# A change to a kernel

A Trainium2 kernel in raw Bass. Each change is traced through the code before it is run; then its result is given, and at the end why.

## The inputs

The reference program's inputs, by name, type and shape:

~~~text
x: float32 [2048, 128]
adj: int32 [2048, 2048]
L0_gnn_W: float32 [128, 128]
L0_gnn_b_W: float32 [128]
L0_gnn_a_vec: float32 [256]
L0_gnn_b_a: float32 [1]
L0_ffn_Wr: float32 [128, 64]
L0_ffn_br: float32 [64]
L0_ffn_W1: float32 [64, 128, 256]
L0_ffn_b1: float32 [64, 256]
L0_ffn_W2: float32 [64, 256, 128]
L0_ffn_b2: float32 [64, 128]
~~~

## The kernel

This version passes the check below. Parts that the changes do not touch are left out, as marked.

~~~python
from contextlib import ExitStack
import concourse.bass as bass
from concourse import mybir
def build(nc, x, adj, weights, biases, w1b, w2, b2, out):
    F32, BF16, I32, U32 = mybir.dt.float32, mybir.dt.bfloat16, mybir.dt.int32, mybir.dt.uint32
    ALU, ACT = mybir.AluOpType, mybir.ActivationFunctionType
    AX = mybir.AxisListType
    P = 128
    N, D = x.shape
    T = N // P
    E = b2.shape[0]
    HID = w2.shape[2] * P
    HB = HID // P
    TOPK = 2
    GRP = 4
    START = [0, 4, 8, 11, 14, T]
    NG = len(START) - 1
    SIZE = [START[q + 1] - START[q] for q in range(NG)]
    SLOT = [0, GRP, 0, 3, 6]
    COUNTED = 3
    CB = 4
    W1W = HID + HB
    ROW = D + 2
    ID_COL, GATE_COL = D, D + 1
    MAX_TILES = TOPK * N // P + E - 1
    U = 8
    UW = 4
    TILES = -(-MAX_TILES // U) * U
    assert TILES <= P and TILES % (2 * U) == 0
    EPS = 1e-5
    SLOPE = 0.2
    PENALTY = -(2.0 ** 53)
    SKIP = 1 << 20
    LOWEST = -3.0e38
    ctx = ExitStack()
    with ctx:
        def sb(name, shape, dt=F32):
            return ctx.enter_context(nc.sbuf_tensor(name, shape, dt))
        def sem(name):
            return ctx.enter_context(nc.semaphore(name))
        table = nc.dram_tensor("table", (E * N, ROW), F32, kind="Internal").ap()
        result = nc.dram_tensor("result", (TOPK * N, D), F32, kind="Internal").ap()
        arena = sb("arena", [P, 12 * N + 2 * T])
        def carver(at):
            def carve(width, *dims):
                view = arena[:, at[0]:at[0] + width]
                at[0] += width
                return view
            return carve
        carve = carver([0])
# ... lines 51 to 57 left out
        carve = carver([0])
        w1a = carve(E * W1W).rearrange("p (e w) -> p e w", e=E)
        rows_in = carve(U * ROW).rearrange("p (u w) -> p u w", u=U)
        xgT = carve(U * P).rearrange("p (u i) -> p u i", u=U)
        hT = carve(U * HB * P).rearrange("p (u b i) -> p u b i", u=U, b=HB)
        ys = carve(U * D).rearrange("p (u d) -> p u d", u=U)
        w1s = carve(UW * W1W).rearrange("p (u w) -> p u w", u=UW)
        t_rep = carve(3 * P).rearrange("p (k i) -> p k i", k=3)
        etab = carve(2 * P).bitcast(I32).rearrange("p (k i) -> p k i", k=2)
        skip = carve(P)
        crow, strow, tg, t_hot = (carve(E) for _ in range(4))
        t_junk = carve(2 * E).rearrange("p (k e) -> p k e", k=2)
        combT = arena[0:E, 2 * N:3 * N]
        zl = arena[:, 0:2 * N].rearrange("p (k t d) -> p k t d", k=TOPK, t=T)
# ... lines 72 to 74 left out
        w2s = sb("w2s", [P, E, HB, D])
        store_row = sb("store_row", [P, U], I32)
        rows_out = sb("rows_out", [P, T, TOPK, ROW])
        x2T = sb("x2T", [P, GRP * P])
        a2rep, bwrep, a2w = (x2T[:, k * P:(k + 1) * P] for k in range(3))
        ident = sb("ident", [P, P])
        before = sb("before", [P, P], BF16)
        upto = sb("upto", [P, P], BF16)
        ones = sb("ones", [P, P], BF16)
        iota_e = sb("iota_e", [P, E])
        iota_i = sb("iota_i", [P, E], I32)
        pidx_i = sb("pidx_i", [P, 1], I32)
        pidx = sb("pidx", [P, 1])
# ... lines 88 to 112 left out
        both = sb("both", [P, 2 * GRP, E], BF16)
# ... lines 114 to 125 left out
        comb = sb("comb", [P, T, E])
        fill = comb[:, :, :].rearrange("p t e -> p (t e)")[:, 0:ROW]
        ci = sb("ci", [E, 1], I32)
        ci2 = sb("ci2", [E, 1], I32)
        ntf = sb("ntf", [E, 1])
        ntrep = sb("ntrep", [E, P], BF16)
        t_e = sb("t_e", [P, 1])
        t_c = sb("t_c", [P, 1])
        t_s = sb("t_s", [P, 1])
        t_k = sb("t_k", [P, 1])
        t_last = sb("t_last", [P, 1])
        t_start = sb("t_start", [P, 1])
        t_ec = sb("t_ec", [P, 1])
        t_vals = sb("t_vals", [P, 3])
        bank = [ctx.enter_context(nc.psum_tensor(f"bank{i}", [P, 512], F32)) for i in range(8)]
        OB, M0, M1 = bank[4:6], bank[6], bank[7]
        d_x = [sem(f"d_x{i}") for i in range(4)]
        d_small = sem("d_small")
        d_w2 = sem("d_w2")
        d_adj = [sem(f"d_adj{i}") for i in range(4)]
        d_fill = sem("d_fill")
        d_put = sem("d_put")
        s_const = sem("s_const")
        s_pool = sem("s_pool")
        s_fill = sem("s_fill")
# ... lines 151 to 169 left out
        s_lk = sem("s_lk")
        s_pt = sem("s_pt")
        s_ea = sem("s_ea")
        s_o = sem("s_o")
# ... lines 174 to 198 left out
        s_tp = sem("s_tp")
        s_tt = sem("s_tt")
        s_tab = sem("s_tab")
        e_r = [sem(f"e_r{i}") for i in range(U)]
        e_put = [sem(f"e_put{i}") for i in range(U)]
        e_xt = sem("e_xt")
        e_xts = sem("e_xts")
        e_h = sem("e_h")
        e_ha = sem("e_ha")
        e_hb = sem("e_hb")
        e_y = sem("e_y")
        e_ys = sem("e_ys")
        e_id = sem("e_id")
# ... lines 212 to 215 left out
        d_w1 = sem("d_w1")
        s_nm2 = sem("s_nm2")
        e_wc = sem("e_wc")
        block = ctx.enter_context(nc.Block())
        def xp(u):
            return bank[u % 2][:, 0:P]
        def hp(u, b):
            return bank[2 + 2 * b + u % 2][:, 0:P]
        def yp(u):
            return bank[6 + u % 2][:, 0:D]
        def kept(q):
            return slice(SLOT[q], SLOT[q] + SIZE[q])
        def low(t):
            return low_r[:, t % 2, :]
        def numbers(engine, name):
            return [engine.alloc_register(f"{name}{u}") for u in range(U)]
        @block.sync
        def _(sp):
            xt = x.rearrange("(t p) d -> p t d", p=P)
            for c in range(4):
                sp.dma_start(xs[:, 4 * c:4 * c + 4, :], xt[:, 4 * c:4 * c + 4, :]).then_inc(d_x[c], 16)
            FILLS = 8
            padded = table.rearrange("(e n) w -> n e w", e=E)[0:P, :, :]
            for t in range(4, T):
                sp.wait_ge(s_lk, t - 3)
                if 4 <= t < 4 + FILLS:
                    e0, ne = (t - 4) * (E // FILLS), E // FILLS
                    if t == 4:
                        sp.wait_ge(s_fill, 3)
                    sp.dma_start(padded[:, e0:e0 + ne, :],
                                 fill.rearrange("p (e w) -> p e w", e=1).to_broadcast([P, ne, ROW])).then_inc(d_fill, 16)
                if t >= 12:
                    e0, ne = (t - 12) * (E // 4), E // 4
                    sp.dma_start(w2s[:, e0:e0 + ne, :, :], w2[:, e0:e0 + ne, :, :]).then_inc(d_w2, 16)
            CH = 8
            for c in range(E // CH):
                last = (c + 1) * CH * W1W
                if last <= 4 * N:
                    sp.wait_ge(s_lk, T)
                elif last <= 7 * N:
                    sp.wait_ge(s_pt, 4 * T)
                else:
                    sp.wait_ge(s_o, T)
                sp.dma_start(w1a[:, c * CH:(c + 1) * CH, :], w1b[:, c * CH:(c + 1) * CH, :]).then_inc(d_w1, 16)
            sp.wait_ge(s_tab, 3)
            first_row = numbers(sp, "first_row")
            sp.wait_ge(d_put, 16 * TOPK * T)
            sp.load(first_row, etab[0:1, 1, 0:U])
            for u in range(U):
                r = sp.snap(first_row[u], min_val=0, max_val=E * N - P)
                sp.dma_start(rows_in[:, u, :], table[bass.ds(r, P), :]).then_inc(e_r[u], 16)
            with sp.Fori(1, TILES // U) as i:
                sp.load(first_row, etab[0:1, 1, bass.ds(i * U, U)])
                for u in range(U):
                    r = sp.snap(first_row[u], min_val=0, max_val=E * N - P)
                    sp.wait_ge(e_ys, i * U + (u + 1 - U))
                    sp.wait_ge(e_id, i * U + (u + 1 - U))
                    sp.dma_start(rows_in[:, u, :], table[bass.ds(r, P), :]).then_inc(e_r[u], 16)
            for u in range(U):
                sp.wait_ge(e_put[u], 16 * (TILES // U))
            zt = result.rearrange("(k t p) d -> p k t d", k=TOPK, p=P)
            for c in range(4):
                for k in range(TOPK):
                    sp.dma_start(zl[:, k, 4 * c:4 * c + 4, :], zt[:, k, 4 * c:4 * c + 4, :]).then_inc(d_z[c], 16)
            ot = out.rearrange("(t p) d -> p t d", p=P)
            for c in range(4):
                sp.wait_ge(s_f2, c + 1)
                sp.dma_start(ot[:, 4 * c:4 * c + 4, :], xs[:, 4 * c:4 * c + 4, :]).then_inc(d_out, 16)
            sp.wait_ge(d_out, 64)
        @block.gpsimd
        def _(pool):
            def link(ins, n=[0]):
                n[0] += 1
                ins.then_inc(s_pl, 1)
                pool.wait_ge(s_pl, n[0])
            def load(t):
                if t >= 4:
                    pool.wait_ge(s_pen, t - 3)
                pool.dma_start(adj_r[:, t % 4, :], adj[t * P:(t + 1) * P, :]).then_inc(d_adj[t % 4], 16)
# ... lines 295 to 298 left out
            pool.memset(fill, 0.0).then_inc(s_fill, 1)
            pool.wait_ge(s_fill, 1)
            pool.memset(fill[:, ID_COL:ID_COL + 1].bitcast(I32), SKIP).then_inc(s_fill, 2)
# ... lines 302 to 307 left out
            pool.iota(iota_i[:, :], pattern=[[1, E]], base=0, channel_multiplier=0)
            pool.iota(ids[:, :, :], pattern=[[P, T], [N, TOPK]], base=0, channel_multiplier=1)
            link(pool.iota(pidx_i[:, :], pattern=[[1, 1]], base=0, channel_multiplier=1))
            pool.tensor_copy(iota_e[:, :], iota_i[:, :])
# ... lines 312 to 333 left out
            def place(q, t):
                pool.wait_ge(s_pos, q + 1)
                for k in range(TOPK):
                    pool.indirect_dma_start(table[:, :], bass.IndirectOffsetOnAxis(pos[:, t, k:k + 1], 0),
                                            rows_out[:, t, k, :], None).then_inc(d_put, 16)
            def combine(q):
                n = SIZE[q]
                if q >= 1:
                    pool.wait_ge(s_comb, q)
                for k in range(TOPK):
                    ins = pool.tensor_tensor(cm[:, k, 0:n, :], hot[:, k, kept(q), :],
                                             gate[:, k, kept(q)].rearrange("p (g e) -> p g e", e=1).to_broadcast([P, n, E]), ALU.mult)
                link(ins)
                pool.tensor_tensor(comb[:, START[q]:START[q + 1], :], cm[:, 0, 0:n, :], cm[:, 1, 0:n, :], ALU.add).then_inc(s_comb, 1)
            load(4)
            for s in range(T + 7):
# ... lines 350 to 353 left out
                if s == START[1] + 6:
                    pool.wait_ge(d_fill, 16 * 8)
# ... lines 356 to 364 left out
            for q in range(2, NG):
                combine(q)
            limit = pool.alloc_register("last_result_row")
            pool.reg_mov(limit, TOPK * N - 1)
            def store(u):
                pool.indirect_dma_start(result[:, :], bass.IndirectOffsetOnAxis(store_row[:, u:u + 1], 0),
                                        ys[:, u, :], None, bounds_check=limit, oob_is_err=False).then_inc(e_put[u], 16)
            rounds = 2
            for n in range(rounds * U):
                pool.wait_ge(e_ys, n + 1)
                pool.wait_ge(e_id, n + 1)
                store(n % U)
            tile = pool.alloc_register("tiles_stored")
            pool.reg_mov(tile, rounds * U + 1)
            with pool.Fori(1, TILES // (rounds * U)) as i:
                for n in range(rounds * U):
                    pool.wait_ge(e_ys, tile)
                    pool.wait_ge(e_id, tile)
                    pool.reg_add(tile, tile, 1)
                    store(n % U)
        @block.scalar
        def _(act):
# ... lines 387 to 438 left out
            def relu(u, n):
                act.wait_ge(e_h, n)
                act.activation(hT[:, u, 0, :], hp(u, 0), ACT.Relu, bias=w1s[:, u % UW, HID:HID + 1]).then_inc(e_ha, 1)
            def weigh(u, n, stored=None):
                act.wait_ge(e_y, n)
                if stored is not None:
                    act.wait_ge(e_put[u], stored)
                act.activation(ys[:, u, :], yp(u), ACT.Copy, scale=rows_in[:, u, GATE_COL:GATE_COL + 1]).then_inc(e_ys, 1)
            relu(0, 1)
            for u in range(U):
                relu((u + 1) % U, u + 2)
                weigh(u, u + 1)
            with act.Fori(1, TILES // U - 1) as i:
                for u in range(U):
                    relu((u + 1) % U, i * U + (u + 2))
                    weigh(u, i * U + (u + 1), i * 16)
            for u in range(U):
                if u < U - 1:
                    relu(u + 1, TILES - U + u + 2)
                weigh(u, TILES - U + u + 1, 16 * (TILES // U - 1))
# ... lines 459 to 462 left out
        def _(dve):
            chain = [0]
            def link(ins):
                chain[0] += 1
                ins.then_inc(s_dve, 1)
                dve.wait_ge(s_dve, chain[0])
# ... lines 469 to 605 left out
            dve.wait_ge(s_tp, 1)
            link(dve.tensor_scalar(ci[:, :], M0[0:E, 0:1], float(P - 1), None, ALU.add))
            dve.tensor_copy(crow[:, :], M0[:, E:2 * E])
            link(dve.tensor_scalar(ci2[:, :], ci[:, :], P.bit_length() - 1, None, ALU.arith_shift_right))
            link(dve.tensor_copy(ntf[:, :], ci2[:, :]))
            dve.tensor_copy(ntrep[:, :], ntf[:, :].to_broadcast([E, P])).then_inc(s_tt, 1)
            dve.wait_ge(s_tp, 2)
            link(dve.tensor_copy(strow[:, :], M0[:, 3 * E:4 * E]))
            link(dve.tensor_scalar(tg[:, :], M0[:, 2 * E:3 * E], pidx[:, :], None, ALU.is_le))
            link(dve.tensor_reduce(t_e[:, :], tg[:, :], AX.X, ALU.add))
            link(dve.tensor_scalar(t_hot[:, :], iota_e[:, :], t_e[:, :], None, ALU.is_equal))
            dve.tensor_tensor(t_junk[:, 0, :], t_hot[:, :], crow[:, :], ALU.mult)
            link(dve.tensor_tensor(t_junk[:, 1, :], t_hot[:, :], strow[:, :], ALU.mult))
            dve.tensor_reduce(t_c[:, :], t_junk[:, 0, :], AX.X, ALU.add)
            link(dve.tensor_reduce(t_s[:, :], t_junk[:, 1, :], AX.X, ALU.add))
            dve.tensor_scalar(t_last[:, :], t_c[:, :], float(-P), 0.0, ALU.add, ALU.max)
            link(dve.tensor_tensor(t_k[:, :], pidx[:, :], t_s[:, :], ALU.subtract))
            link(dve.tensor_scalar(t_k[:, :], t_k[:, :], float(P), None, ALU.mult))
            dve.tensor_scalar(t_ec[:, :], t_e[:, :], float(E - 1), None, ALU.min)
            link(dve.tensor_tensor(t_start[:, :], t_k[:, :], t_last[:, :], ALU.min))
            dve.tensor_copy(t_vals[:, 0:1], t_ec[:, :])
            dve.scalar_tensor_tensor(t_vals[:, 1:2], t_ec[:, :], float(N), t_start[:, :], ALU.mult, ALU.add)
            link(dve.tensor_tensor(t_vals[:, 2:3], t_k[:, :], t_start[:, :], ALU.subtract))
            dve.tensor_copy(t_rep[:, :, :], t_vals[:, :].rearrange("p (k o) -> p k o", o=1).to_broadcast([P, 3, P])).then_inc(s_tt, 1)
            dve.wait_ge(s_tp, 3)
            dve.tensor_copy(etab[:, :, :], M0[:, 0:2 * P].rearrange("p (k o) -> p k o", k=2)).then_inc(s_tab, 1)
            dve.tensor_scalar(skip[:, :], M0[:, 2 * P:3 * P], pidx[:, :], float(SKIP), ALU.is_gt, ALU.mult).then_inc(s_tab, 2)
            def take(u, n, t, e, stored=None):
                dve.wait_ge(e_xt, n)
                dve.tensor_copy(xgT[:, u, :], xp(u)).then_inc(e_xts, 1)
                e = dve.snap(e, min_val=0, max_val=E - 1)
                dve.tensor_copy(w1s[:, u % UW, :], w1a[:, bass.ds(e, 1), :].rearrange("p e w -> p (e w)")).then_inc(e_wc, 1)
                if stored is not None:
                    dve.wait_ge(e_put[u], stored)
                dve.tensor_tensor(store_row[:, u:u + 1], rows_in[:, u, ID_COL:ID_COL + 1].bitcast(I32), skip[:, t],
                                  ALU.add).then_inc(e_id, 1)
            def relu(u, n):
                dve.wait_ge(e_h, n)
                dve.tensor_scalar(hT[:, u, 1, :], hp(u, 1), w1s[:, u % UW, HID + 1:HID + 2], 0.0, ALU.add, ALU.max).then_inc(e_hb, 1)
            dve.wait_ge(s_tab, 3)
            dve.wait_ge(d_w1, 16 * (E // 8))
            expert = numbers(dve, "expert")
            dve.load(expert, etab[0:1, 0, 0:U])
            for u in range(U):
                take(u, u + 1, slice(u, u + 1), expert[u])
                if u:
                    relu(u - 1, u)
            with dve.Fori(1, TILES // U) as i:
                dve.load(expert, etab[0:1, 0, bass.ds(i * U, U)])
                for u in range(U):
                    take(u, i * U + (u + 1), bass.ds(i * U + u, 1), expert[u], i * 16)
                    relu((u - 1) % U, i * U + u)
            relu(U - 1, TILES)
# ... lines 659 to 669 left out
        def _(pe):
# ... lines 671 to 767 left out
            for n, c in enumerate(total):
                pe.matmul(M0[0:E, 0:1], c, ones[:, 0:1], start=(n == 0), stop=(n == len(total) - 1))
            for n, c in enumerate(total):
                ins = pe.matmul(M0[:, E:2 * E], ones[:, :], c, start=(n == 0), stop=(n == len(total) - 1))
            ins.then_inc(s_tp, 1)
            pe.wait_ge(s_tt, 1)
            pe.matmul(M0[:, 2 * E:3 * E], ntrep[:, :], upto[0:E, 0:E], start=True, stop=True)
            pe.matmul(M0[:, 3 * E:4 * E], ntrep[:, :], before[0:E, 0:E], start=True, stop=True).then_inc(s_tp, 1)
            pe.wait_ge(s_tt, 2)
            for k in range(3):
                ins = pe.matmul(M0[:, P * k:P * k + P], t_rep[:, k, :], ident[:, :], start=True, stop=True)
            ins.then_inc(s_tp, 1)
            def take(u, w):
                pe.wait_ge(e_r[u], w)
                pe.transpose(xp(u), rows_in[:, u, 0:D], ident[:, :]).then_inc(e_xt, 1)
            def up(u, n):
                pe.wait_ge(e_wc, n)
                for b in range(HB):
                    ins = pe.matmul(hp(u, b), w1s[:, u % UW, P * b:P * b + P], xgT[:, u, :], start=True, stop=True)
                ins.then_inc(e_h, 1)
            def down(u, n, e):
                e = pe.snap(e, min_val=0, max_val=E - 1)
                pe.wait_ge(e_ha, n)
                pe.wait_ge(e_hb, n)
                for b in range(HB):
                    ins = pe.matmul(yp(u), hT[:, u, b, :], w2s[:, bass.ds(e, 1), b, :].rearrange("p e d -> p (e d)"),
                                    start=(b == 0), stop=(b == HB - 1))
                ins.then_inc(e_y, 1)
            pe.wait_ge(d_w2, 16 * 4)
            pe.wait_ge(s_tab, 3)
            expert = numbers(pe, "expert")
            take(0, 16)
            take(1, 16)
            up(0, 1)
            more = numbers(pe, "expert_of_second_round")
            pe.load(expert, etab[0:1, 0, 0:U])
            for u in range(U):
                take((u + 2) % U, 16 if u + 2 < U else 32)
                up((u + 1) % U, u + 2)
                down(u, u + 1, expert[u])
            with pe.Fori(0, (TILES // U - 2) // 2) as i:
                pe.load(expert, etab[0:1, 0, bass.ds(i * 2 * U + U, U)])
                for n in range(2 * U):
                    if n == U:
                        pe.load(more, etab[0:1, 0, bass.ds(i * 2 * U + 2 * U, U)])
                    take((n + 2) % U, i * 32 + (32 + 16 * ((n + 2) // U)))
                    up((n + 1) % U, i * 2 * U + (U + n + 2))
                    down(n % U, i * 2 * U + (U + n + 1), expert[n] if n < U else more[n - U])
            pe.load(expert, etab[0:1, 0, TILES - U:TILES])
            for u in range(U):
                if u + 2 < U:
                    take(u + 2, 16 * (TILES // U))
                if u + 1 < U:
                    up(u + 1, TILES - U + u + 2)
                down(u, TILES - U + u + 1, expert[u])
            pe.wait_ge(e_ys, TILES)
# ... lines 824 to 834 left out
def kernel(**inputs):
# ... lines 836 to 853 left out
    aps = [nc.dram_tensor(f"in_{k}", v.shape, mybir.dt.from_np(v.dtype), kind="ExternalInput").ap() for k, v in arrays.items()]
    out = nc.dram_tensor("out", a["x"].shape, mybir.dt.float32, kind="ExternalOutput").ap()
# ... lines 856 to 859 left out
~~~

## The check

Each version is built for the chip and then run in the instruction-level simulator with its race detector on. The run must end, and the outputs must be finite and agree with the reference within bounds. A version can fail by a data race, a semaphore race, a deadlock, NaN or inf, wrong values, a read of memory that it has not written, or a refusal by the build. The simulator fills memory that was never written with NaN and refuses most reads of bytes that still belong to an earlier tile.

## Change 1, to the kernel above

~~~diff
--- before.py
+++ after.py
@@ -22,15 +22,15 @@
     W1W = HID + HB
     ROW = D + 2
     ID_COL, GATE_COL = D, D + 1
-    MAX_TILES = TOPK * N // P + E - 1
-    U = 8
-    UW = 4
-    TILES = -(-MAX_TILES // U) * U
-    assert TILES <= P and TILES % (2 * U) == 0
+    NB = TOPK * N // P
+    LAST = E - 1
+    PAIRS = NB + LAST
+    UH, UY, UW, UG = 4, 3, 8, 8
+    CHUNKS = [0, 8, 24, 40, 56, 72, 88, PAIRS]
+    assert PAIRS <= P
     EPS = 1e-5
     SLOPE = 0.2
     PENALTY = -(2.0 ** 53)
-    SKIP = 1 << 20
     LOWEST = -3.0e38
     ctx = ExitStack()
     with ctx:
@@ -56,24 +56,29 @@
         h = carve(T * (D + 2)).rearrange("p (t d) -> p t d", t=T)
         pen = carve(N).bitcast(BF16).rearrange("p (s n) -> p s n", s=2)
         carve = carver([0])
-        w1a = carve(E * W1W).rearrange("p (e w) -> p e w", e=E)
-        rows_in = carve(U * ROW).rearrange("p (u w) -> p u w", u=U)
-        xgT = carve(U * P).rearrange("p (u i) -> p u i", u=U)
-        hT = carve(U * HB * P).rearrange("p (u b i) -> p u b i", u=U, b=HB)
-        ys = carve(U * D).rearrange("p (u d) -> p u d", u=U)
+        y_all = carve(NB * D).rearrange("p (b d) -> p b d", b=NB)
+        rows_in = carve(NB * ROW).rearrange("p (b w) -> p b w", b=NB)
+        xT_all = carve(NB * P)
+        hT = carve(UH * HB * P).rearrange("p (u b i) -> p u b i", u=UH, b=HB)
         w1s = carve(UW * W1W).rearrange("p (u w) -> p u w", u=UW)
-        t_rep = carve(3 * P).rearrange("p (k i) -> p k i", k=3)
-        etab = carve(2 * P).bitcast(I32).rearrange("p (k i) -> p k i", k=2)
-        skip = carve(P)
-        crow, strow, tg, t_hot = (carve(E) for _ in range(4))
-        t_junk = carve(2 * E).rearrange("p (k e) -> p k e", k=2)
-        combT = arena[0:E, 2 * N:3 * N]
-        zl = arena[:, 0:2 * N].rearrange("p (k t d) -> p k t d", k=TOPK, t=T)
+        r_sums = carve(4 * PAIRS).rearrange("p (k i) -> p k i", k=4)
+        etab = carve(3 * PAIRS).bitcast(I32)
+        etab_pe = etab[0:1, 0:2 * PAIRS].rearrange("p (i k) -> p i k", k=2)
+        etab_y = etab[0:1, 2 * PAIRS:3 * PAIRS]
+        blk_i, blk_s = (carve(PAIRS).bitcast(I32) for _ in range(2))
+        blk_f, blk, lo, hi, above, mask = (carve(PAIRS) for _ in range(6))
+        w_later, w_here = (carve(NB)[0:E, :] for _ in range(2))
+        in_block = carve(P)[0:E, :]
+        gidx_f = carve(NB)
+        gidx = carve(NB).bitcast(I32)
+        edge_i, edge_s = (carve(4).bitcast(I32)[0:E, :] for _ in range(2))
+        edge, edge_f, tiles, span = (carve(4)[0:E, :] for _ in range(4))
+        combT = carve(N)[0:E, :]
+        zl = xT_all.rearrange("p (k t d) -> p k t d", k=TOPK, t=T)
         xh, xhT = z_r[:, 1, :].rearrange("p (t d) -> p t d", t=T), z_r[:, 2, :]
         s8 = sb("s8", [P, T])
         xs = sb("xs", [P, T, D])
         w2s = sb("w2s", [P, E, HB, D])
-        store_row = sb("store_row", [P, U], I32)
         rows_out = sb("rows_out", [P, T, TOPK, ROW])
         x2T = sb("x2T", [P, GRP * P])
         a2rep, bwrep, a2w = (x2T[:, k * P:(k + 1) * P] for k in range(3))
@@ -81,8 +86,12 @@
         before = sb("before", [P, P], BF16)
         upto = sb("upto", [P, P], BF16)
         ones = sb("ones", [P, P], BF16)
-        iota_e = sb("iota_e", [P, E])
-        iota_i = sb("iota_i", [P, E], I32)
+        iota_p = sb("iota_p", [P, P])
+        iota_i = sb("iota_i", [P, P], I32)
+        iota_e, iota_b, iota_t = iota_p[:, 0:E], iota_p[:, 0:NB], iota_p[:, 0:PAIRS]
+        ones_f = sb("ones_f", [E, P])
+        before_f = sb("before_f", [E, E])
+        upto_f = sb("upto_f", [E, E])
         pidx_i = sb("pidx_i", [P, 1], I32)
         pidx = sb("pidx", [P, 1])
         ids = sb("ids", [P, T, TOPK], I32)
@@ -124,30 +133,15 @@
         cm = rk
         nm2 = sb("nm2", [P, T])
         comb = sb("comb", [P, T, E])
-        fill = comb[:, :, :].rearrange("p t e -> p (t e)")[:, 0:ROW]
-        ci = sb("ci", [E, 1], I32)
-        ci2 = sb("ci2", [E, 1], I32)
-        ntf = sb("ntf", [E, 1])
-        ntrep = sb("ntrep", [E, P], BF16)
-        t_e = sb("t_e", [P, 1])
-        t_c = sb("t_c", [P, 1])
-        t_s = sb("t_s", [P, 1])
-        t_k = sb("t_k", [P, 1])
-        t_last = sb("t_last", [P, 1])
-        t_start = sb("t_start", [P, 1])
-        t_ec = sb("t_ec", [P, 1])
-        t_vals = sb("t_vals", [P, 3])
         bank = [ctx.enter_context(nc.psum_tensor(f"bank{i}", [P, 512], F32)) for i in range(8)]
         OB, M0, M1 = bank[4:6], bank[6], bank[7]
         d_x = [sem(f"d_x{i}") for i in range(4)]
         d_small = sem("d_small")
         d_w2 = sem("d_w2")
         d_adj = [sem(f"d_adj{i}") for i in range(4)]
-        d_fill = sem("d_fill")
         d_put = sem("d_put")
         s_const = sem("s_const")
         s_pool = sem("s_pool")
-        s_fill = sem("s_fill")
         s_prep = sem("s_prep")
         s_stat = sem("s_stat")
         s_rstd = sem("s_rstd")
@@ -197,82 +191,66 @@
         s_b2 = sem("s_b2")
         s_base = sem("s_base")
         s_tp = sem("s_tp")
-        s_tt = sem("s_tt")
         s_tab = sem("s_tab")
-        e_r = [sem(f"e_r{i}") for i in range(U)]
-        e_put = [sem(f"e_put{i}") for i in range(U)]
+        s_edge = sem("s_edge")
+        s_where = sem("s_where")
+        s_gidx = sem("s_gidx")
+        s_mask = sem("s_mask")
+        s_zero = sem("s_zero")
+        s_tri = sem("s_tri")
+        e_g = [sem(f"e_g{i}") for i in range(UG)]
+        e_w = [sem(f"e_w{i}") for i in range(UW)]
         e_xt = sem("e_xt")
         e_xts = sem("e_xts")
         e_h = sem("e_h")
         e_ha = sem("e_ha")
         e_hb = sem("e_hb")
         e_y = sem("e_y")
+        e_acc = sem("e_acc")
         e_ys = sem("e_ys")
-        e_id = sem("e_id")
+        e_put = sem("e_put")
         d_z = [sem(f"d_z{i}") for i in range(4)]
         s_f1 = sem("s_f1")
         s_f2 = sem("s_f2")
         d_out = sem("d_out")
-        d_w1 = sem("d_w1")
         s_nm2 = sem("s_nm2")
-        e_wc = sem("e_wc")
         block = ctx.enter_context(nc.Block())
-        def xp(u):
-            return bank[u % 2][:, 0:P]
-        def hp(u, b):
-            return bank[2 + 2 * b + u % 2][:, 0:P]
-        def yp(u):
-            return bank[6 + u % 2][:, 0:D]
+        def hp(p, b):
+            return bank[p % UH][:, P * b:P * b + P]
+        def yp(p):
+            return bank[4 + p % UY][:, 0:D]
+        def xp(b):
+            return bank[7][:, P * (b % 2):P * (b % 2) + P]
         def kept(q):
             return slice(SLOT[q], SLOT[q] + SIZE[q])
         def low(t):
             return low_r[:, t % 2, :]
-        def numbers(engine, name):
-            return [engine.alloc_register(f"{name}{u}") for u in range(U)]
+        def load_pairs(engine, name, p, table, width):
+            c = CHUNKS.index(p)
+            regs = [engine.alloc_register(f"{name}{i}") for i in range(width * (CHUNKS[c + 1] - p))]
+            engine.load(regs, table)
+            return regs
         @block.sync
         def _(sp):
             xt = x.rearrange("(t p) d -> p t d", p=P)
             for c in range(4):
                 sp.dma_start(xs[:, 4 * c:4 * c + 4, :], xt[:, 4 * c:4 * c + 4, :]).then_inc(d_x[c], 16)
-            FILLS = 8
-            padded = table.rearrange("(e n) w -> n e w", e=E)[0:P, :, :]
-            for t in range(4, T):
+            for t in range(8, T):
                 sp.wait_ge(s_lk, t - 3)
-                if 4 <= t < 4 + FILLS:
-                    e0, ne = (t - 4) * (E // FILLS), E // FILLS
-                    if t == 4:
-                        sp.wait_ge(s_fill, 3)
-                    sp.dma_start(padded[:, e0:e0 + ne, :],
-                                 fill.rearrange("p (e w) -> p e w", e=1).to_broadcast([P, ne, ROW])).then_inc(d_fill, 16)
-                if t >= 12:
-                    e0, ne = (t - 12) * (E // 4), E // 4
-                    sp.dma_start(w2s[:, e0:e0 + ne, :, :], w2[:, e0:e0 + ne, :, :]).then_inc(d_w2, 16)
-            CH = 8
-            for c in range(E // CH):
-                last = (c + 1) * CH * W1W
-                if last <= 4 * N:
-                    sp.wait_ge(s_lk, T)
-                elif last <= 7 * N:
-                    sp.wait_ge(s_pt, 4 * T)
-                else:
-                    sp.wait_ge(s_o, T)
-                sp.dma_start(w1a[:, c * CH:(c + 1) * CH, :], w1b[:, c * CH:(c + 1) * CH, :]).then_inc(d_w1, 16)
-            sp.wait_ge(s_tab, 3)
-            first_row = numbers(sp, "first_row")
-            sp.wait_ge(d_put, 16 * TOPK * T)
-            sp.load(first_row, etab[0:1, 1, 0:U])
-            for u in range(U):
-                r = sp.snap(first_row[u], min_val=0, max_val=E * N - P)
-                sp.dma_start(rows_in[:, u, :], table[bass.ds(r, P), :]).then_inc(e_r[u], 16)
-            with sp.Fori(1, TILES // U) as i:
-                sp.load(first_row, etab[0:1, 1, bass.ds(i * U, U)])
-                for u in range(U):
-                    r = sp.snap(first_row[u], min_val=0, max_val=E * N - P)
-                    sp.wait_ge(e_ys, i * U + (u + 1 - U))
-                    sp.wait_ge(e_id, i * U + (u + 1 - U))
-                    sp.dma_start(rows_in[:, u, :], table[bass.ds(r, P), :]).then_inc(e_r[u], 16)
-            for u in range(U):
-                sp.wait_ge(e_put[u], 16 * (TILES // U))
+                e0, ne = (t - 8) * (E // 8), E // 8
+                sp.dma_start(w2s[:, e0:e0 + ne, :, :], w2[:, e0:e0 + ne, :, :]).then_inc(d_w2, 16)
+            sp.wait_ge(s_tab, 1)
+            for p in range(PAIRS):
+                if p in CHUNKS:
+                    c0, c1 = p, CHUNKS[CHUNKS.index(p) + 1]
+                    expert = load_pairs(sp, f"sp{p}_", p, etab_pe[:, c0:c1, 0], 1)
+                if p >= UW:
+                    sp.wait_ge(e_h, p - UW + 1)
+                    sp.wait_ge(e_ha, p - UW + 1)
+                    sp.wait_ge(e_hb, p - UW + 1)
+                e = sp.snap(expert[p - c0], min_val=0, max_val=E - 1)
+                sp.dma_start(w1s[:, p % UW, :], w1b[:, bass.ds(e, 1), :].rearrange("p e w -> p (e w)")).then_inc(e_w[p % UW], 16)
+            sp.wait_ge(e_put, 16 * NB)
             zt = result.rearrange("(k t p) d -> p k t d", k=TOPK, p=P)
             for c in range(4):
                 for k in range(TOPK):
@@ -296,19 +274,16 @@
             link(pool.memset(ident[:, :], 0.0))
             pool.affine_select(out=ident[:, :], in_=ident[:, :], compare_op=ALU.not_equal, fill=1.0,
                                base=0, pattern=[[-1, P]], channel_multiplier=1).then_inc(s_const, 1)
-            pool.memset(fill, 0.0).then_inc(s_fill, 1)
-            pool.wait_ge(s_fill, 1)
-            pool.memset(fill[:, ID_COL:ID_COL + 1].bitcast(I32), SKIP).then_inc(s_fill, 2)
             pool.memset(h[:, :, D + 1:D + 2], 1.0).then_inc(s_pool, 1)
             link(pool.memset(ones[:, :], 1.0))
             pool.affine_select(out=before[:, :], in_=ones[:, :], compare_op=ALU.is_gt, fill=0.0,
                                base=0, pattern=[[1, P]], channel_multiplier=-1).then_inc(s_pool, 1)
             pool.affine_select(out=upto[:, :], in_=ones[:, :], compare_op=ALU.is_ge, fill=0.0,
                                base=0, pattern=[[1, P]], channel_multiplier=-1).then_inc(s_pool, 1)
-            pool.iota(iota_i[:, :], pattern=[[1, E]], base=0, channel_multiplier=0)
+            pool.iota(iota_i[:, :], pattern=[[1, P]], base=0, channel_multiplier=0)
             pool.iota(ids[:, :, :], pattern=[[P, T], [N, TOPK]], base=0, channel_multiplier=1)
             link(pool.iota(pidx_i[:, :], pattern=[[1, 1]], base=0, channel_multiplier=1))
-            pool.tensor_copy(iota_e[:, :], iota_i[:, :])
+            pool.tensor_copy(iota_p[:, :], iota_i[:, :])
             pool.tensor_copy(pidx[:, :], pidx_i[:, :])
             pool.memset(cnt[:, 0, :], 0.0).then_inc(s_pool, 1)
             for c in range(4):
@@ -346,13 +321,14 @@
                 link(ins)
                 pool.tensor_tensor(comb[:, START[q]:START[q + 1], :], cm[:, 0, 0:n, :], cm[:, 1, 0:n, :], ALU.add).then_inc(s_comb, 1)
             load(4)
+            pool.memset(ones_f[:, :], 1.0)
+            pool.tensor_copy(before_f[:, :], before[0:E, 0:E])
+            pool.tensor_copy(upto_f[:, :], upto[0:E, 0:E]).then_inc(s_tri, 1)
             for s in range(T + 7):
                 if 0 <= s - 3 < T:
                     rstd_of(s - 3)
                 if s + 5 < T:
                     load(s + 5)
-                if s == START[1] + 6:
-                    pool.wait_ge(d_fill, 16 * 8)
                 for q in range(NG):
                     z = START[q + 1]
                     if s == z + 5 and q < COUNTED:
@@ -362,26 +338,19 @@
                             place(q, START[q] + j)
                     if q < 2 and s == z + 6:
                         combine(q)
+            pool.wait_ge(s_gidx, 1)
+            pool.wait_ge(d_put, 16 * TOPK * T)
+            for b in range(NB):
+                if b >= UG:
+                    pool.wait_ge(e_g[b % UG], 16 * (b // UG))
+                pool.indirect_dma_start(rows_in[:, b, :], None, table[:, :],
+                                        bass.IndirectOffsetOnAxis(gidx[:, b:b + 1], 0)).then_inc(e_g[b % UG], 16)
             for q in range(2, NG):
                 combine(q)
-            limit = pool.alloc_register("last_result_row")
-            pool.reg_mov(limit, TOPK * N - 1)
-            def store(u):
-                pool.indirect_dma_start(result[:, :], bass.IndirectOffsetOnAxis(store_row[:, u:u + 1], 0),
-                                        ys[:, u, :], None, bounds_check=limit, oob_is_err=False).then_inc(e_put[u], 16)
-            rounds = 2
-            for n in range(rounds * U):
-                pool.wait_ge(e_ys, n + 1)
-                pool.wait_ge(e_id, n + 1)
-                store(n % U)
-            tile = pool.alloc_register("tiles_stored")
-            pool.reg_mov(tile, rounds * U + 1)
-            with pool.Fori(1, TILES // (rounds * U)) as i:
-                for n in range(rounds * U):
-                    pool.wait_ge(e_ys, tile)
-                    pool.wait_ge(e_id, tile)
-                    pool.reg_add(tile, tile, 1)
-                    store(n % U)
+            for b in range(NB):
+                pool.wait_ge(e_ys, b + 1)
+                pool.indirect_dma_start(result[:, :], bass.IndirectOffsetOnAxis(rows_in[:, b, ID_COL:ID_COL + 1].bitcast(I32), 0),
+                                        y_all[:, b, :], None).then_inc(e_put, 16)
         @block.scalar
         def _(act):
             act.dma_start(wts[:, :], weights).then_inc(d_small, 16)
@@ -436,26 +405,28 @@
                         route_a(q)
                     if s == START[q + 1] + 5:
                         route_b(q)
-            def relu(u, n):
-                act.wait_ge(e_h, n)
-                act.activation(hT[:, u, 0, :], hp(u, 0), ACT.Relu, bias=w1s[:, u % UW, HID:HID + 1]).then_inc(e_ha, 1)
-            def weigh(u, n, stored=None):
-                act.wait_ge(e_y, n)
-                if stored is not None:
-                    act.wait_ge(e_put[u], stored)
-                act.activation(ys[:, u, :], yp(u), ACT.Copy, scale=rows_in[:, u, GATE_COL:GATE_COL + 1]).then_inc(e_ys, 1)
-            relu(0, 1)
-            for u in range(U):
-                relu((u + 1) % U, u + 2)
-                weigh(u, u + 1)
-            with act.Fori(1, TILES // U - 1) as i:
-                for u in range(U):
-                    relu((u + 1) % U, i * U + (u + 2))
-                    weigh(u, i * U + (u + 1), i * 16)
-            for u in range(U):
-                if u < U - 1:
-                    relu(u + 1, TILES - U + u + 2)
-                weigh(u, TILES - U + u + 1, 16 * (TILES // U - 1))
+            for k in range(2):
+                act.activation(y_all[:, 16 * k:16 * k + 16, :],
+                               ident[:, :].rearrange("p (b d) -> p b d", b=1).to_broadcast([P, 16, D]), ACT.Copy, scale=0.0).then_inc(s_zero, 1)
+            def x_evac(b):
+                act.wait_ge(e_xt, b + 1)
+                act.activation(xT_all[:, P * b:P * b + P], xp(b), ACT.Copy).then_inc(e_xts, 1)
+            def relu(p):
+                act.wait_ge(e_h, p + 1)
+                act.activation(hT[:, p % UH, 0, :], hp(p, 0), ACT.Relu, bias=w1s[:, p % UW, HID:HID + 1]).then_inc(e_ha, 1)
+            def weigh(b):
+                act.wait_ge(e_acc, b + LAST + 1)
+                act.activation(y_all[:, b, :], y_all[:, b, :], ACT.Copy, scale=rows_in[:, b, GATE_COL:GATE_COL + 1]).then_inc(e_ys, 1)
+            x_evac(0)
+            x_evac(1)
+            for p in range(PAIRS):
+                relu(p)
+                if p + 2 < NB:
+                    x_evac(p + 2)
+                if p >= LAST + 2:
+                    weigh(p - LAST - 2)
+            weigh(NB - 2)
+            weigh(NB - 1)
             for q in range(NG):
                 act.wait_ge(s_ct, q + 1)
                 act.activation(combT[:, START[q] * P:START[q + 1] * P], bank[q][0:E, 0:SIZE[q] * P], ACT.Copy).then_inc(s_cts, 1)
@@ -603,59 +574,65 @@
                         top2(q)
                     if s == START[q + 1] + 6:
                         place(q)
+            c_e, o_e, end_e = (edge[:, k:k + 1] for k in range(3))
+            n_e, p_e, pend_e, w_e = (tiles[:, k:k + 1] for k in range(4))
             dve.wait_ge(s_tp, 1)
-            link(dve.tensor_scalar(ci[:, :], M0[0:E, 0:1], float(P - 1), None, ALU.add))
-            dve.tensor_copy(crow[:, :], M0[:, E:2 * E])
-            link(dve.tensor_scalar(ci2[:, :], ci[:, :], P.bit_length() - 1, None, ALU.arith_shift_right))
-            link(dve.tensor_copy(ntf[:, :], ci2[:, :]))
-            dve.tensor_copy(ntrep[:, :], ntf[:, :].to_broadcast([E, P])).then_inc(s_tt, 1)
+            dve.tensor_copy(c_e, M0[0:E, 0:1]).then_inc(s_edge, 1)
             dve.wait_ge(s_tp, 2)
-            link(dve.tensor_copy(strow[:, :], M0[:, 3 * E:4 * E]))
-            link(dve.tensor_scalar(tg[:, :], M0[:, 2 * E:3 * E], pidx[:, :], None, ALU.is_le))
-            link(dve.tensor_reduce(t_e[:, :], tg[:, :], AX.X, ALU.add))
-            link(dve.tensor_scalar(t_hot[:, :], iota_e[:, :], t_e[:, :], None, ALU.is_equal))
-            dve.tensor_tensor(t_junk[:, 0, :], t_hot[:, :], crow[:, :], ALU.mult)
-            link(dve.tensor_tensor(t_junk[:, 1, :], t_hot[:, :], strow[:, :], ALU.mult))
-            dve.tensor_reduce(t_c[:, :], t_junk[:, 0, :], AX.X, ALU.add)
-            link(dve.tensor_reduce(t_s[:, :], t_junk[:, 1, :], AX.X, ALU.add))
-            dve.tensor_scalar(t_last[:, :], t_c[:, :], float(-P), 0.0, ALU.add, ALU.max)
-            link(dve.tensor_tensor(t_k[:, :], pidx[:, :], t_s[:, :], ALU.subtract))
-            link(dve.tensor_scalar(t_k[:, :], t_k[:, :], float(P), None, ALU.mult))
-            dve.tensor_scalar(t_ec[:, :], t_e[:, :], float(E - 1), None, ALU.min)
-            link(dve.tensor_tensor(t_start[:, :], t_k[:, :], t_last[:, :], ALU.min))
-            dve.tensor_copy(t_vals[:, 0:1], t_ec[:, :])
-            dve.scalar_tensor_tensor(t_vals[:, 1:2], t_ec[:, :], float(N), t_start[:, :], ALU.mult, ALU.add)
-            link(dve.tensor_tensor(t_vals[:, 2:3], t_k[:, :], t_start[:, :], ALU.subtract))
-            dve.tensor_copy(t_rep[:, :, :], t_vals[:, :].rearrange("p (k o) -> p k o", o=1).to_broadcast([P, 3, P])).then_inc(s_tt, 1)
+            dve.tensor_copy(edge[:, 1:3], M0[0:E, 1:3])
+            dve.tensor_copy(edge_i[:, 0:2], M0[0:E, 1:3])
+            link(dve.tensor_scalar(edge_i[:, 2:3], M0[0:E, 2:3], float(P - 1), None, ALU.add))
+            link(dve.tensor_scalar(edge_s[:, 0:3], edge_i[:, 0:3], P.bit_length() - 1, None, ALU.arith_shift_right))
+            link(dve.tensor_copy(edge_f[:, 0:3], edge_s[:, 0:3]))
+            dve.tensor_tensor(n_e, edge_f[:, 2:3], edge_f[:, 0:1], ALU.subtract).then_inc(s_edge, 1)
+            dve.scalar_tensor_tensor(span[:, 0:1], edge_f[:, 1:2], float(-P), end_e, ALU.mult, ALU.add)
+            link(dve.tensor_scalar(w_e, c_e, -1.0, float(N), ALU.mult, ALU.add))
+            dve.tensor_scalar(w_later, iota_b[0:E, :], edge_f[:, 1:2], w_e, ALU.is_gt, ALU.mult)
+            dve.tensor_scalar(w_here, iota_b[0:E, :], edge_f[:, 1:2], w_e, ALU.is_equal, ALU.mult)
+            dve.tensor_scalar(in_block, iota_p[0:E, :], span[:, 0:1], None, ALU.is_ge).then_inc(s_where, 1)
             dve.wait_ge(s_tp, 3)
-            dve.tensor_copy(etab[:, :, :], M0[:, 0:2 * P].rearrange("p (k o) -> p k o", k=2)).then_inc(s_tab, 1)
-            dve.tensor_scalar(skip[:, :], M0[:, 2 * P:3 * P], pidx[:, :], float(SKIP), ALU.is_gt, ALU.mult).then_inc(s_tab, 2)
-            def take(u, n, t, e, stored=None):
-                dve.wait_ge(e_xt, n)
-                dve.tensor_copy(xgT[:, u, :], xp(u)).then_inc(e_xts, 1)
-                e = dve.snap(e, min_val=0, max_val=E - 1)
-                dve.tensor_copy(w1s[:, u % UW, :], w1a[:, bass.ds(e, 1), :].rearrange("p e w -> p (e w)")).then_inc(e_wc, 1)
-                if stored is not None:
-                    dve.wait_ge(e_put[u], stored)
-                dve.tensor_tensor(store_row[:, u:u + 1], rows_in[:, u, ID_COL:ID_COL + 1].bitcast(I32), skip[:, t],
-                                  ALU.add).then_inc(e_id, 1)
-            def relu(u, n):
-                dve.wait_ge(e_h, n)
-                dve.tensor_scalar(hT[:, u, 1, :], hp(u, 1), w1s[:, u % UW, HID + 1:HID + 2], 0.0, ALU.add, ALU.max).then_inc(e_hb, 1)
-            dve.wait_ge(s_tab, 3)
-            dve.wait_ge(d_w1, 16 * (E // 8))
-            expert = numbers(dve, "expert")
-            dve.load(expert, etab[0:1, 0, 0:U])
-            for u in range(U):
-                take(u, u + 1, slice(u, u + 1), expert[u])
-                if u:
-                    relu(u - 1, u)
-            with dve.Fori(1, TILES // U) as i:
-                dve.load(expert, etab[0:1, 0, bass.ds(i * U, U)])
-                for u in range(U):
-                    take(u, i * U + (u + 1), bass.ds(i * U + u, 1), expert[u], i * 16)
-                    relu((u - 1) % U, i * U + u)
-            relu(U - 1, TILES)
+            link(dve.tensor_copy(tiles[:, 1:3], M0[0:E, 3:5]))
+            dve.tensor_scalar(r_sums[0:E, 0, :], iota_t[0:E, :], pend_e, c_e, ALU.is_ge, ALU.mult)
+            dve.tensor_scalar(r_sums[0:E, 1, :], iota_t[0:E, :], p_e, c_e, ALU.is_ge, ALU.mult)
+            dve.tensor_scalar(r_sums[0:E, 2, :], iota_t[0:E, :], pend_e, n_e, ALU.is_ge, ALU.mult)
+            dve.tensor_scalar(r_sums[0:E, 3, :], iota_t[0:E, :], pend_e, None, ALU.is_ge).then_inc(s_edge, 1)
+            dve.wait_ge(s_tp, 4)
+            link(dve.scalar_tensor_tensor(gidx_f, iota_b, float(P), M1[:, 0:NB], ALU.mult, ALU.add))
+            dve.tensor_scalar(gidx, gidx_f, pidx[:, :], None, ALU.add).then_inc(s_gidx, 1)
+            dve.wait_ge(s_tp, 5)
+            o_p, end_p, first_p, e_p = (bank[0][:, k * PAIRS:(k + 1) * PAIRS] for k in range(4))
+            dve.tensor_copy(blk_i, o_p)
+            dve.tensor_scalar(etab_pe[:, :, 0], e_p[0:1, :], float(E - 1), None, ALU.min)
+            link(dve.tensor_tensor(blk_f, iota_t, first_p, ALU.subtract))
+            link(dve.tensor_scalar(blk_s, blk_i, P.bit_length() - 1, None, ALU.arith_shift_right))
+            link(dve.tensor_tensor(blk, blk_s, blk_f, ALU.add))
+            dve.tensor_scalar(etab_pe[:, :, 1], blk[0:1, :], float(NB - 1), float(P), ALU.min, ALU.mult)
+            dve.tensor_scalar(etab_y, blk[0:1, :], float(NB - 1), None, ALU.min).then_inc(s_tab, 1)
+            dve.scalar_tensor_tensor(lo, blk, float(-P), o_p, ALU.mult, ALU.add)
+            link(dve.scalar_tensor_tensor(hi, blk, float(-P), end_p, ALU.mult, ALU.add))
+            link(dve.tensor_scalar(above, lo, pidx[:, :], None, ALU.is_le))
+            dve.scalar_tensor_tensor(mask, hi, pidx[:, :], above, ALU.is_gt, ALU.mult).then_inc(s_mask, 1)
+            dve.wait_ge(s_mask, 1)
+            def relu(p):
+                dve.wait_ge(e_h, p + 1)
+                dve.tensor_scalar(hT[:, p % UH, 1, :], hp(p, 1), w1s[:, p % UW, HID + 1:HID + 2], 0.0, ALU.add, ALU.max).then_inc(e_hb, 1)
+            def gather(p, b):
+                dve.wait_ge(e_y, p + 1)
+                if p:
+                    dve.wait_ge(e_acc, p)
+                b = dve.snap(b, min_val=0, max_val=NB - 1)
+                y = y_all[:, bass.ds(b, 1), :].rearrange("p b d -> p (b d)")
+                dve.scalar_tensor_tensor(y, yp(p), mask[:, p:p + 1], y, ALU.mult, ALU.add).then_inc(e_acc, 1)
+            dve.wait_ge(s_zero, 2)
+            relu(0)
+            relu(1)
+            for p in range(PAIRS):
+                if p in CHUNKS:
+                    c0, c1 = p, CHUNKS[CHUNKS.index(p) + 1]
+                    block_of = load_pairs(dve, f"dve{p}_", p, etab_y[:, c0:c1], 1)
+                if p + 2 < PAIRS:
+                    relu(p + 2)
+                gather(p, block_of[p - c0])
             for q in range(NG):
                 base(q)
             for c in range(4):
@@ -766,61 +743,60 @@
                         route_c(q)
             total = earlier(NG)
             for n, c in enumerate(total):
-                pe.matmul(M0[0:E, 0:1], c, ones[:, 0:1], start=(n == 0), stop=(n == len(total) - 1))
-            for n, c in enumerate(total):
-                ins = pe.matmul(M0[:, E:2 * E], ones[:, :], c, start=(n == 0), stop=(n == len(total) - 1))
+                ins = pe.matmul(M0[0:E, 0:1], c, ones[:, 0:1], start=(n == 0), stop=(n == len(total) - 1))
             ins.then_inc(s_tp, 1)
-            pe.wait_ge(s_tt, 1)
-            pe.matmul(M0[:, 2 * E:3 * E], ntrep[:, :], upto[0:E, 0:E], start=True, stop=True)
-            pe.matmul(M0[:, 3 * E:4 * E], ntrep[:, :], before[0:E, 0:E], start=True, stop=True).then_inc(s_tp, 1)
-            pe.wait_ge(s_tt, 2)
-            for k in range(3):
-                ins = pe.matmul(M0[:, P * k:P * k + P], t_rep[:, k, :], ident[:, :], start=True, stop=True)
-            ins.then_inc(s_tp, 1)
-            def take(u, w):
-                pe.wait_ge(e_r[u], w)
-                pe.transpose(xp(u), rows_in[:, u, 0:D], ident[:, :]).then_inc(e_xt, 1)
-            def up(u, n):
-                pe.wait_ge(e_wc, n)
+            pe.wait_ge(s_tri, 1)
+            pe.wait_ge(s_edge, 1)
+            pe.matmul(M0[0:E, 1:2], before_f[:, :], edge[:, 0:1], start=True, stop=True)
+            pe.matmul(M0[0:E, 2:3], upto_f[:, :], edge[:, 0:1], start=True, stop=True).then_inc(s_tp, 1)
+            pe.wait_ge(s_edge, 2)
+            pe.matmul(M0[0:E, 3:4], before_f[:, :], tiles[:, 0:1], start=True, stop=True)
+            pe.matmul(M0[0:E, 4:5], upto_f[:, :], tiles[:, 0:1], start=True, stop=True).then_inc(s_tp, 1)
+            pe.wait_ge(s_where, 1)
+            pe.matmul(M1[:, 0:NB], ones_f[:, :], w_later, start=True, stop=False)
+            pe.matmul(M1[:, 0:NB], in_block, w_here, start=False, stop=True).then_inc(s_tp, 1)
+            pe.wait_ge(s_edge, 3)
+            pe.matmul(bank[0][:, 0:4 * PAIRS], ones_f[:, :], r_sums[0:E, :, :].rearrange("e k i -> e (k i)"), start=True, stop=True).then_inc(s_tp, 1)
+            def take(b):
+                pe.wait_ge(e_g[b % UG], 16 * (b // UG + 1))
+                if b >= 2:
+                    pe.wait_ge(e_xts, b - 1)
+                pe.transpose(xp(b), rows_in[:, b, 0:D], ident[:, :]).then_inc(e_xt, 1)
+            def up(p, column):
+                pe.wait_ge(e_w[p % UW], 16 * (p // UW + 1))
+                pe.wait_ge(e_xts, min(p, NB - 1) + 1)
+                column = pe.snap(column, min_val=0, max_val=(NB - 1) * P)
                 for b in range(HB):
-                    ins = pe.matmul(hp(u, b), w1s[:, u % UW, P * b:P * b + P], xgT[:, u, :], start=True, stop=True)
+                    ins = pe.matmul(hp(p, b), w1s[:, p % UW, P * b:P * b + P], xT_all[:, bass.ds(column, P)], start=True, stop=True)
                 ins.then_inc(e_h, 1)
-            def down(u, n, e):
+            def down(p, e):
                 e = pe.snap(e, min_val=0, max_val=E - 1)
-                pe.wait_ge(e_ha, n)
-                pe.wait_ge(e_hb, n)
+                pe.wait_ge(e_ha, p + 1)
+                pe.wait_ge(e_hb, p + 1)
+                if p >= UY:
+                    pe.wait_ge(e_acc, p - UY + 1)
                 for b in range(HB):
-                    ins = pe.matmul(yp(u), hT[:, u, b, :], w2s[:, bass.ds(e, 1), b, :].rearrange("p e d -> p (e d)"),
+                    ins = pe.matmul(yp(p), hT[:, p % UH, b, :], w2s[:, bass.ds(e, 1), b, :].rearrange("p e d -> p (e d)"),
                                     start=(b == 0), stop=(b == HB - 1))
                 ins.then_inc(e_y, 1)
-            pe.wait_ge(d_w2, 16 * 4)
-            pe.wait_ge(s_tab, 3)
-            expert = numbers(pe, "expert")
-            take(0, 16)
-            take(1, 16)
-            up(0, 1)
-            more = numbers(pe, "expert_of_second_round")
-            pe.load(expert, etab[0:1, 0, 0:U])
-            for u in range(U):
-                take((u + 2) % U, 16 if u + 2 < U else 32)
-                up((u + 1) % U, u + 2)
-                down(u, u + 1, expert[u])
-            with pe.Fori(0, (TILES // U - 2) // 2) as i:
-                pe.load(expert, etab[0:1, 0, bass.ds(i * 2 * U + U, U)])
-                for n in range(2 * U):
-                    if n == U:
-                        pe.load(more, etab[0:1, 0, bass.ds(i * 2 * U + 2 * U, U)])
-                    take((n + 2) % U, i * 32 + (32 + 16 * ((n + 2) // U)))
-                    up((n + 1) % U, i * 2 * U + (U + n + 2))
-                    down(n % U, i * 2 * U + (U + n + 1), expert[n] if n < U else more[n - U])
-            pe.load(expert, etab[0:1, 0, TILES - U:TILES])
-            for u in range(U):
-                if u + 2 < U:
-                    take(u + 2, 16 * (TILES // U))
-                if u + 1 < U:
-                    up(u + 1, TILES - U + u + 2)
-                down(u, TILES - U + u + 1, expert[u])
-            pe.wait_ge(e_ys, TILES)
+            pe.wait_ge(d_w2, 16 * 8)
+            pe.wait_ge(s_tab, 1)
+            pe.wait_ge(s_mask, 1)
+            pair = load_pairs(pe, "pe0_", 0, etab_pe[:, 0:CHUNKS[1], :].rearrange("p i k -> p (i k)"), 2)
+            for b in range(3):
+                take(b)
+            up(0, pair[1])
+            up(1, pair[3])
+            for p in range(PAIRS):
+                if p + 3 < NB:
+                    take(p + 3)
+                if p + 2 < PAIRS:
+                    if p + 2 in CHUNKS:
+                        c0, c1 = p + 2, CHUNKS[CHUNKS.index(p + 2) + 1]
+                        pair += load_pairs(pe, f"pe{c0}_", c0, etab_pe[:, c0:c1, :].rearrange("p i k -> p (i k)"), 2)
+                    up(p + 2, pair[2 * (p + 2) + 1])
+                down(p, pair[2 * p])
+            pe.wait_ge(e_acc, PAIRS)
             for q in range(NG):
                 pe.wait_ge(s_comb, q + 1)
                 for g in range(SIZE[q]):
~~~

### Trace

**1. Hunks in order.**
- Constants: `NB`, `LAST`, `PAIRS`, rings `UH, UY, UW, UG = 4, 3, 8, 8`, `CHUNKS`.
- Second arena carve: `y_all`, `rows_in`, `xT_all`, `hT`, `w1s`, tables, `combT`; `zl` aliases `xT_all`.
- SBUF: `store_row`, `fill`, `t_*` removed; `iota_p`, `ones_f`, `before_f`, `upto_f` added.
- Semaphores: `d_fill`, `s_fill`, `s_tt`, `e_r`, `e_id`, `d_w1`, `e_wc` removed; `s_edge`, `s_where`, `s_gidx`, `s_mask`, `s_zero`, `s_tri`, `e_g`, `e_w`, `e_acc` added; `e_put` becomes one semaphore.
- PSUM: `hp` puts both halves in `bank[p % 4]`; `yp` uses banks 4 to 6; `xp` uses two column halves of `bank[7]`; `load_pairs` is added.
- Sync: table fill removed, `w2s` in 8 loads, one `w1s` load per pair.
- GpSimd: wider iota, fp32 triangles, gathers into `rows_in`, scatters from `y_all`.
- ScalarE: zeroes `y_all`; `x_evac`, `relu`, `weigh`.
- VectorE: new tables via `M0`, `M1`, `bank[0]`; `relu`, `gather`.
- TensorE: five table stages; `take`, `up`, `down` unrolled.

**2. Sizes.** `xs` loads 4 × 4 tiles, so T = 16, N = 2048 and NB = 32. `CHUNKS` has 88 below `PAIRS`, and `bank[0][:, 0:4 * PAIRS]` must fit 512 columns. E = 64 gives PAIRS = 95 and 380 columns; the old TILES was then 96, which meets `TILES % 16 == 0`. D = 128 follows from `xp`. HB = 2 follows from the two relu halves, so W1W = 258.

**3. Arena.** Capacity is 12·2048 + 32 = 24608 words. The carve is 4096 + 4160 + 4096 + 1024 + 2064 + 380 + 285 + 190 + 570 + 64 + 128 + 64 + 8 + 16 + 2048 = 19193 words, which fits. `zl` needs 2·16·128 = 4096 = `NB * P`. The new SBUF tensors add about 2 KiB while `t_*` go. The full total cannot be formed, since many tensors are left out.

**4. Registers.** `load_pairs` names registers `f"{name}{i}"` with a fresh `name` per chunk, so TensorE allocates 2·95 = 190, and sync and VectorE 95 each. The passing code had at most 16 ring registers on one engine. No line frees any, and TensorE's `pair +=` keeps all of them in one list. The names do not clash: `pe8_` index 8 is `pe8_8`, while `pe88_` starts at `pe88_0`. The Trainium skill does not say how many registers a sequencer has. A refusal by the build is therefore possible but not shown, and the question stays open.

**5. `M0` in the table stage.** VectorE increments `s_edge` to 2 on `dve.tensor_tensor(n_e, ...)`. Its `M0[0:E, 1:3]` reads come earlier and three `link` waits follow them, so TensorE's write of columns 3:5 is ordered. After `s_tp` 3, TensorE moves to `M1` and `bank[0]`, so the `M0[0:E, 3:5]` copy has bank 6 alone. The VectorE read of `M1` (bank 7) precedes `s_mask`, and TensorE runs `pe.wait_ge(s_mask, 1)` before `take(0)` writes bank 7. The same wait covers the `bank[0]` reads of `o_p` and `end_p` before `up(0)`.

**6. Zeroing of `y_all`.** ScalarE writes arena words 0 to 4095 with no new wait, over tensors of the first carve. Whether their readers have finished depends on `route_a` and `route_b` and on the first carve, which are left out. `ident` × 0.0 is finite, and VectorE waits `s_zero` 2 before the first `gather`.

**7. Gather counts.** Slot b % 8 is reissued only after `pool.wait_ge(e_g[b % UG], 16 * (b // UG))`: b = 8 waits for 16, b = 31 waits for 48. `take(31)` waits `e_g[7]` ≥ 64, which is its fourth DMA. One DMA is in flight per semaphore, so no count is ambiguous. For `e_w`, the load for p = 8 waits `e_h` ≥ 1, which `up(0)` gives only after `e_w[0]` ≥ 16. `e_put` is awaited only at its full 512.

**8. Bank 7: can TensorE write while ScalarE reads?** `xp(b)` is `bank[7][:, P * (b % 2):...]`, on all 128 partitions.
- `take(0)`: waits `e_g[0]` ≥ 16, writes columns 0:128, `e_xt` = 1.
- `x_evac(0)`: waits `e_xt` ≥ 1, reads bank 7 columns 0:128.
- `take(1)`: b < 2, so its only wait is `e_g[1]` ≥ 16. It writes bank 7 columns 128:256. Nothing orders it against `x_evac(0)`.
- `take(2)`: waits `e_xts` ≥ 1, so `x_evac(0)` is done, but `x_evac(1)` is the one that raises `e_xts` to 2. The transpose into 0:128 is unordered with the read of 128:256.
- In the loop, p = 0 runs `take(3)` with `e_xts` ≥ 2 after `up(1)` needed the same value; `x_evac(2)` is outstanding in the same bank.

The old `xp` used `bank[u % 2]`, two separate banks. The Trainium skill, "PSUM — Partial Sum Buffer", states that two engines on one bank and quadrant collide even at disjoint columns, and that guarding must go by bank rather than by address. The pair `take(1)` and `x_evac(0)` lacks any such guard on every schedule.

**9. Banks 0 to 3: two readers.** `up(0)` writes `hp(0, 0)` at columns 0:128 and `hp(0, 1)` at 128:256, both in `bank[0]`, then `e_h` = 1. ScalarE `relu(0)` reads `hp(p, 0)` after `act.wait_ge(e_h, p + 1)`. VectorE `relu(0)` reads `hp(p, 1)` after `dve.wait_ge(e_h, p + 1)`. Both are released by one increment and no wait links them. The old `bank[2 + 2 * b + u % 2]` separated the halves. The same page counts a ScalarE read with a VectorE read as a collision. This repeats for all 95 pairs.

**10. Ring reuse.** `up(4)` rewrites `bank[0]` in trip p = 2, after `down(0)` waited `e_ha` and `e_hb` ≥ 1. `down(3)` rewrites bank 4 after `e_acc` ≥ 1. `relu(4)` rewrites `hT` slot 0 after `e_h` ≥ 5, issued behind `down(0)` and `down(1)`, and matmuls complete in program order. These three reuses hold.

**11. Progress.** `up(2)` needs `e_xts` ≥ 3; `x_evac(2)` follows `relu(0)` and needs `take(2)`, already issued. `take(p + 3)` needs `x_evac(p + 1)`, issued after `relu(p − 1)`, whose `up` is earlier. `weigh(0)` at p = 65 needs `e_acc` ≥ 64, which depends only on `relu` up to 63. `weigh(31)` needs 95 = PAIRS. No cycle appears.

**12. Indices.** The pair index of block b is at most b + 63, so `weigh(b)` follows every unmasked add. Two adjacent experts that meet exactly on a block edge share no block, so pairs can be fewer than 95. Surplus pairs clamp to block 31, whose `weigh` waits for all 95. An empty expert gets n = 0 or 1 with `lo` = `hi`, so its mask is zero.

**13. Forecast.** The register count of step 4 would be met first if the build has a lower limit, but the printed lines do not establish one. The fault that the code shows on every schedule is the unguarded sharing of `bank[7]` between `take(1)` and `x_evac(0)`. It is followed by the ScalarE and VectorE reads of `bank[0]` in `relu(0)`. The run is expected to stop on a PSUM bank conflict, with a build refusal as the second possibility.

Verdict before the run: it fails with a data race (chance of passing: 6 in 100).

### Result

The version failed with a data race.

~~~text
PsumBankConflict: PSUM bank conflict (core 0): PE WRITE(bank7) and the earlier Activation READ(bank7) both use PSUM bank 7, partitions 0-31, and nothing orders them: the earlier instruction is Activation instruction #184 and engine PE is only synchronized with Activation instructions through #181.
Prior Instruction I-1976 : ACT Activation wait:S[e_xt]>=1 out=[dt.float32@arena_set+8256:[[24608, 128], [1, 128]]] in=[dt.float32@bank7_set:[[512, 128], [1, 128]], 0, 1, 0] func=ActivationFunctionType.Copy  update:S[e_xts]++1
Current Instruction I-5042 :  PE Matmult wait:S[e_g1]>=16 out=[dt.float32@bank7_set+128:[[512, 128], [1, 128]]] in=[dt.float32@ident_set:[[128, 128], [1, 128]], dt.float32@arena_set+4226:[[24608, 128], [1, 128]]] start_tensor_calc=True stop_tensor_calc=True is_transpose=True tile_size=(128, 128) tile_position=(0, 0)  update:S[e_xt]++1
~~~

## Trying a fix

Step 8 found this: the PE write waiting `e_g1` >= 16 is `take(1)`, to `bank7` columns 128:256, and Activation #184, waiting `e_xt` >= 1, is `x_evac(0)`; PE is synchronized only through #181. Step 9 names the same slip in `hp`, so both need ordering by bank.

~~~diff
--- before.py
+++ after.py
@@ -217,5 +217,5 @@
         block = ctx.enter_context(nc.Block())
         def hp(p, b):
-            return bank[p % UH][:, P * b:P * b + P]
+            return bank[2 * b + p % 2][:, 0:P]
         def yp(p):
             return bank[4 + p % UY][:, 0:D]
@@ -760,10 +760,13 @@
             def take(b):
                 pe.wait_ge(e_g[b % UG], 16 * (b // UG + 1))
-                if b >= 2:
-                    pe.wait_ge(e_xts, b - 1)
+                if b >= 1:
+                    pe.wait_ge(e_xts, b)
                 pe.transpose(xp(b), rows_in[:, b, 0:D], ident[:, :]).then_inc(e_xt, 1)
             def up(p, column):
                 pe.wait_ge(e_w[p % UW], 16 * (p // UW + 1))
                 pe.wait_ge(e_xts, min(p, NB - 1) + 1)
+                if p >= 2:
+                    pe.wait_ge(e_ha, p - 1)
+                    pe.wait_ge(e_hb, p - 1)
                 column = pe.snap(column, min_val=0, max_val=(NB - 1) * P)
                 for b in range(HB):
~~~

Each `take(b)` now follows `x_evac(b - 1)`. ScalarE reads `hp` only in banks 0 and 1, VectorE only in banks 2 and 3, and `up(p)` waits for both `relu(p - 2)` before rewriting. No cycle appears: `take(p + 3)` needs `x_evac(p + 2)`, which follows `relu(p)`, whose `up(p)` is already issued. `hT` keeps four slots. The build admitted the registers. The remaining risk is a later fault in the tables, gathers or aliases that the early stop hid. Chance of passing: 80 in 100.

The patched version passed the check.

The pass confirms that the build accepts the patched version and that no race or cycle shows in it; it was not run on a chip. The patch cures the fault. It gives up the overlap of a transpose with the neighbouring block's evacuation, and `hp` falls from four slots to two, so `up(p)` also waits for `relu(p - 2)`. The `hp` hunk was not tested alone, so its need is unproven by a run.

## Why change 1 failed

The rule comes from the Trainium skill, "PSUM — Partial Sum Buffer": two engines may not use one bank and quadrant at once, even at disjoint columns. Before the change, `bank[u % 2]` gave neighbouring transposes separate banks.

A chip would be harmed: where the accesses overlap, that page reports a collision error and wrong read data.

The trace in hindsight. Step 8 decided it and named the exact pair. Step 11 is inexact where it says that `e_acc` ≥ 64 depends only on `relu` up to 63: that holds for ScalarE, but VectorE issues `relu(65)` before `gather(63)`, so it also needs `up(65)`. TensorE issues `up(65)` before `down(63)`, and it waits on no later ScalarE work, so the step's conclusion of no cycle stands. In the patched version `up(65)` also needs both `relu(63)`, which come earlier on their engines.

The register doubt of step 4 is settled: the build accepted the kernel. Step 9's shared `hp` bank was not reached by the failing run, and the patched version does not have it. Step 10's first reuse moves: there `up(2)` already rewrites banks 0 and 2, in trip 0, behind its own waits for `relu(0)`. Step 2 inferred E = 64 and D = 128, and the message's offsets 4226 and 8256 confirm D and NB. Step 6 rested on left-out lines.

To carry over. When a change packs ring slots into column ranges of one PSUM bank, check each access, reads included, against every other engine's access to that bank and quadrant. A wait that frees only the overwritten columns does not order the neighbouring slot's reader.
